# A change to a kernel

A Trainium2 kernel in raw Bass. Each change is traced through the code before it is run; then its result is given, and at the end why.

## The inputs

From the reference program:

~~~python
kernel_name = 'mk_decoder_postln_d1_seqx_r8_7aa371'
~~~

The reference program's inputs, by name, type and shape:

~~~text
x: float32 [2, 256, 256]
ctx_512: float32 [2, 512, 64]
L0_attn_Wq_down: float32 [64, 256]
L0_attn_bq_down: float32 [64]
L0_attn_Wkv_down: float32 [64, 256]
L0_attn_bkv_down: float32 [64]
L0_attn_Wq_up: float32 [128, 64]
L0_attn_bq_up: float32 [128]
L0_attn_Wk_up: float32 [128, 64]
L0_attn_bk_up: float32 [128]
L0_attn_Wv_up: float32 [256, 64]
L0_attn_bv_up: float32 [256]
L0_attn_Wo: float32 [256, 256]
L0_attn_bo: float32 [256]
L0_xattn_Wq: float32 [2048, 256]
L0_xattn_w_kc_q: float32 [16, 128, 192]
L0_xattn_w_kc_kv: float32 [16, 128, 64]
L0_xattn_W_qr: float32 [16, 192, 64]
L0_xattn_W_kr: float32 [16, 64, 64]
L0_xattn_Wo: float32 [256, 2048]
L0_ffn_gate: float32 [8, 256]
L0_ffn_expert_bias: float32 [8]
L0_ffn_w1: float32 [8, 128, 256]
L0_ffn_w2: float32 [8, 256, 128]
L0_ffn_w3: float32 [8, 128, 256]
L0_ffn_shared_w1: float32 [128, 256]
L0_ffn_shared_w2: float32 [256, 128]
L0_ffn_shared_w3: float32 [128, 256]
~~~

## The kernel

This version passes the check below. Parts that the changes do not touch are left out, as marked.

~~~python
from contextlib import ExitStack
import concourse.bass as bass
from concourse import mybir
F32 = mybir.dt.float32
F32R = mybir.dt.float32r
BF16 = mybir.dt.bfloat16
ACT = mybir.ActivationFunctionType
ALU = mybir.AluOpType
AX = mybir.AxisListType
P = 128
D = 256
T = 512
NT = T // P
SEQ = 256
NH = 16
HD = 16
NQUAD = NH // 4
NPAIR = NH // 2
LK = 512
DC = 64
NKC = LK // P
NE = 8
EPS = 1e-5
KROWS = 3 * HD
NUNIT = 2 * NPAIR
NGRP = 2 * NQUAD
ALAG = 2
LAG = 2
NQ = 2 * LAG + 1
def decoder_layer(nc, x, ctx, Wq_down, bq_down, Wkv_down, bkv_down, Wq_up, bq_up, Wk_up, bk_up, Wv_up,
# ... lines 31 to 33 left out
    with stack:
        def sb(name, shape, dt=F32, scope=stack):
            return scope.enter_context(nc.sbuf_tensor(name, shape, dt))
        def sem(name):
            return stack.enter_context(nc.semaphore(name))
        cx = ExitStack()
        rs = sb("rs", [P, T], scope=cx)
        wos_nat = sb("wos_nat", [P, 2, D], scope=cx)
        lat = sb("lat", [P, T], scope=cx)
        rtmp = sb("rtmp", [P, 2, T], scope=cx)
# ... lines 44 to 49 left out
        cx.close()
        probs = sb("probs", [P, 2, NKC, 512])
        ident = sb("ident", [P, P])
        identb = sb("identb", [P, P], BF16)
# ... lines 54 to 59 stand in the diff
        xT = x1T
        M_sb = sb("M_sb", [P, 2, NPAIR, P])
# ... lines 62 to 68 stand in the diff
        rstd = sb("rstd", [P, 3, NT, 2])
        early = ExitStack()
        ca = ExitStack()
        dense = sb("dense", [P, 2, 2, T], scope=ca)
        dhi = sb("dhi", [P, 2, 2, T], F32R, scope=ca)
        dlo = sb("dlo", [P, 2, 2, T], F32R, scope=ca)
        rc = sb("rc", [P, T], scope=ca)
        ca.close()
# ... lines 77 to 86 stand in the diff
        wq = sb("wq", [P, NH, D], scope=early)
        wcq = sb("wcq", [P, NH, 192], scope=early)
        wqr0 = sb("wqr0", [P, NH, DC], scope=early)
# ... lines 90 to 95 stand in the diff
        wkr = sb("wkr", [P, NPAIR, P], scope=early)
        bo_row = sb("bo_row", [P, D], scope=early)
        bv_row = sb("bv_row", [P, D], scope=early)
        bias_d = sb("bias_d", [P, 1], scope=early)
        bias_u = sb("bias_u", [P, 4], scope=early)
        mneg = sb("mneg", [P, 2, 2, 4], scope=early)
        mhi = sb("mhi", [P, 2, 2, 4], F32R, scope=early)
        msplit = sb("msplit", [P, 2, 2, 4, 2], scope=early)
        mT = sb("mT", [8, 2, SEQ], F32R, scope=early)
        kv_raw = sb("kv_raw", [P, 2 * NKC, DC], scope=early)
        kvc_sb = sb("kvc_sb", [P, NKC, DC], scope=early)
        kvs_sb = sb("kvs_sb", [P, NKC, DC], scope=early)
        kv_tmp = sb("kv_tmp", [P, 2 * NKC, DC], scope=early)
        early.close()
        late = ExitStack()
        ctxn = sb("ctxn", [P, NPAIR, T], scope=late)
        x2 = sb("x2", [P, NT, D], scope=late)
        x2T = sb("x2T", [P, 2, T], scope=late)
        y = sb("y", [P, NT, D], scope=late)
        xe = sb("xe", [P, 2, NE, 2, SEQ], BF16, scope=late)
        xs = sb("xs", [P, 4, 2, D], BF16, scope=late)
        sil = sb("sil", [P, 2, SEQ], scope=late)
        hid = sb("hid", [P, 2, SEQ], BF16, scope=late)
# ... lines 119 to 125 stand in the diff
        psums = sb("psums", [P, 2, 512], scope=late)
        xrcp = sb("xrcp", [P, 2, SEQ], scope=late)
        w1n = sb("w1n", [P, NE, D], BF16, scope=late)
        w3n = sb("w3n", [P, NE, D], BF16, scope=late)
        w2n = sb("w2n", [P, 2, NE, P], BF16, scope=late)
        w13T = sb("w13T", [P, NE, 2, 2, P], BF16, scope=late)
        sw13n = sb("sw13n", [P, 2, D], scope=late)
        sw2n = sb("sw2n", [P, 2, P], scope=late)
        sw13T = sb("sw13T", [P, 2, 2, P], scope=late)
        sw2T = sb("sw2T", [P, D], scope=late)
        gate_n = sb("gate_n", [NE, D], scope=late)
        gateT = sb("gateT", [P, 2, NE], scope=late)
        ebias = sb("ebias", [P, NE], scope=late)
        before = sb("before", [P, NE, NE], scope=late)
        gexp = sb("gexp", [P, NT, NE], scope=late)
        gsc = sb("gsc", [P, 4, NT, NE], scope=late)
        cmp = sb("cmp", [P, 2, NT, NE, NE], scope=late)
        late.close()
        ps = stack.enter_context(nc.psum_tensor("ps", [P, 8, 512], F32))
# ... lines 145 to 148 left out
        ld_bias = sem("ld_bias")
        ld_rope = sem("ld_rope")
        ld_rows = sem("ld_rows")
        ld_kv = sem("ld_kv")
        ld_wkr = sem("ld_wkr")
# ... lines 154 to 160 stand in the diff
        wd_ps = sem("wd_ps")
        wd_sb = sem("wd_sb")
# ... lines 163 to 172 left out
        half_sb = sem("half_sb")
        rot_tmp = sem("rot_tmp")
# ... lines 175 to 178 left out
        hi_sb = sem("hi_sb")
        lo_sb = sem("lo_sb")
        scratch_w = [sem(f"scratch_w{h}") for h in range(2)]
        stack_ld = [sem(f"stack_ld{h}") for h in range(2)]
# ... lines 183 to 186 left out
        mT_ps = sem("mT_ps")
        mT_sb = sem("mT_sb")
        m_ld = [sem(f"m_ld{i}") for i in range(NGRP)]
# ... lines 190 to 203 left out
        WoT_out = sem("WoT_out")
        U_ps = sem("U_ps")
        U_out = sem("U_out")
        kv_rot = sem("kv_rot")
        kvT_ps = sem("kvT_ps")
        kvT_sb = sem("kvT_sb")
# ... lines 210 to 228 left out
        xm_sb = sem("xm_sb")
# ... lines 230 to 250 left out
        up_done = sem("up_done")
        sil_sb = sem("sil_sb")
# ... lines 253 to 259 stand in the diff
        @block.sync
        def _(sp):
            sp.dma_start(x_nat[:], x_rows).then_inc(ld_x, 16)
            sp.dma_start(wd_nat[0:DC, :], Wkv_down).then_inc(ld_down, 16)
            sp.dma_start(wd_nat[DC:P, :], Wq_down).then_inc(ld_down, 16)
# ... lines 265 to 273 stand in the diff
            sp.dma_start(wkr[DC:P, :, DC:P], kr[1]).then_inc(ld_wkr, 16)
            sp.dma_start(wqr0[:], W_qr[:, 0:P, :].rearrange("h q r -> q h r")).then_inc(ld_wqr, 16)
            qr = W_qr[:, P:192, :].rearrange("(p two) q r -> two q p r", two=2)
            sp.dma_start(wqr1[0:DC, :, :], qr[0]).then_inc(ld_wqr, 16)
            sp.dma_start(wqr1[DC:P, :, :], qr[1]).then_inc(ld_wqr, 16)
            def weights(g):
                hs = slice(4 * g, 4 * g + 4)
                sp.dma_start(wq[:, hs, :], xWq.rearrange("(h k) i -> k h i", k=P)[:, hs, :]).then_inc(ld_wg[g], 16)
                sp.dma_start(wcq[:, hs, :], w_kc_q.rearrange("h k q -> k h q")[:, hs, :]).then_inc(ld_wg[g], 16)
# ... lines 283 to 305 stand in the diff
            for i in range(NGRP):
                b, g = i // NQUAD, i % NQUAD
                sp.wait_ge(mT_sb, i + 1)
                for hh in range(4):
                    h = 4 * g + hh
                    r0 = 64 * (h % 2) + KROWS
                    sp.dma_start(QS[r0:r0 + 2, h // 2, b * SEQ:(b + 1) * SEQ].bitcast(F32),
                                 mT[2 * hh:2 * hh + 2, i % 2, :].bitcast(F32)).then_inc(m_ld[i], 16)
            sp.wait_ge(M_out, NPAIR)
            sp.wait_ge(U_out, NPAIR)
            sp.wait_ge(exp_sb, 4 * NGRP)
# ... lines 317 to 320 left out
            sp.dma_start(ebias[:], expert_bias.rearrange("(a e) -> a e", a=1).broadcast_to([P, NE])).then_inc(ld_sh, 16)
# ... lines 322 to 326 left out
        @block.gpsimd
        def _(pool):
            g = nc.gpsimd
            pool.dma_start(kv_raw[:], ctx.rearrange("b (j p) c -> p (b j) c", p=P)).then_inc(ld_kv, 16)
            pool.dma_start(kvc_sb[:], kv_c).then_inc(ld_kv, 16)
            pool.dma_start(kvs_sb[:], kv_s).then_inc(ld_kv, 16)
            g.memset(ident[:], 0.0).then_inc(consts, 1)
            pool.wait_ge(consts, 1)
# ... lines 335 to 345 stand in the diff
            g.memset(V1[:, :, :, HD:HD + 1], 1.0).then_inc(v_init, 1)
            pool.wait_ge(ld_wos, 16)
            for c in range(2):
                g.tensor_copy(WoP_nat[:, c, :, 0:HD],
                              wos_nat[:, c, :].rearrange("p (h r) -> p h r", r=HD)).then_inc(wop_pad, 1)
            g.memset(sel[:], 0.0).then_inc(consts, 1)
            pool.wait_ge(consts, 6)
            g.affine_select(out=sel[:].rearrange("p (g r) -> p g r", g=4), in_=sel[:].rearrange("p (g r) -> p g r", g=4),
                            pattern=[[-32, 4], [0, 32]], compare_op=ALU.not_equal, fill=1.0,
                            base=-HD, channel_multiplier=1).then_inc(consts, 1)
            g.tensor_copy(identb[:], ident[:]).then_inc(consts, 1)
            pool.wait_ge(ld_kv, 48)
            for b in range(2):
                bs = slice(NKC * b, NKC * b + NKC)
                H = DC // 2
                g.tensor_tensor(kv_tmp[:, bs, 0:H], kv_raw[:, bs, H:DC], kvs_sb[:, :, 0:H], ALU.mult).then_inc(kv_rot, 1)
                g.tensor_tensor(kv_tmp[:, bs, H:DC], kv_raw[:, bs, 0:H], kvs_sb[:, :, H:DC], ALU.mult).then_inc(kv_rot, 1)
                g.tensor_tensor(kv_dup[:, bs, 0, :], kv_raw[:, bs, :], kvc_sb[:], ALU.mult).then_inc(kv_rot, 1)
                pool.wait_ge(kv_rot, 5 * b + 3)
                g.tensor_tensor(kv_dup[:, bs, 0, :], kv_dup[:, bs, 0, :], kv_tmp[:, bs, :], ALU.add).then_inc(kv_rot, 1)
                pool.wait_ge(kv_rot, 5 * b + 4)
                g.tensor_copy(kv_dup[:, bs, 1, :], kv_dup[:, bs, 0, :]).then_inc(kv_rot, 1)
            pool.wait_ge(ld_rows, 32)
            pool.wait_ge(xT_ps, 2)
            for t in range(NT):
                g.tensor_tensor(x_nat[:, t, :], x_nat[:, t, :], bo_row[:], ALU.add).then_inc(xbo, 1)
# ... lines 372 to 379 left out
            pool.wait_ge(exp_sb, 4 * NGRP)
            pool.wait_ge(M_out, NPAIR)
            pool.wait_ge(U_out, NPAIR)
# ... lines 383 to 388 left out
            g.affine_select(out=before[:], in_=before[:], pattern=[[1, NE], [-1, NE]], compare_op=ALU.is_gt, fill=0.0,
                            base=0, channel_multiplier=0).then_inc(const2, 1)
            for n in range(NUNIT + LAG - 1):
                m = n - LAG
                if m >= 0:
                    s = m % 2
                    pool.wait_ge(xexp_sb, NKC * m + 2)
# ... lines 396 to 398 left out
                    for kc in range(2, NKC):
                        pool.wait_ge(xexp_sb, NKC * m + kc + 1)
# ... lines 401 to 406 left out
                if n == NPAIR + LAG + 2:
                    reciprocal_root(1, 0)
                if n == NPAIR + LAG + 3:
                    reciprocal_root(1, 1)
            reciprocal_root(1, 2)
            reciprocal_root(1, 3)
# ... lines 413 to 418 stand in the diff
                return ps[:, k, :]
            pe.wait_ge(consts, 2)
            pe.wait_ge(ld_x, 16)
            for c in range(2):
                for t in range(NT):
                    mm = pe.transpose(ps[:, c, t * P:(t + 1) * P], x_nat[:, t, c * P:(c + 1) * P], ident[:])
                mm.then_inc(xT_ps, 1)
            pe.wait_ge(ld_down, 32)
            for c in range(2):
                mm = pe.transpose(ps[:, 2, c * P:(c + 1) * P], wd_nat[:, c * P:(c + 1) * P], ident[:])
            mm.then_inc(wd_ps, 1)
            pe.wait_ge(ld_up, 48)
            pe.transpose(ps[:, 3, 0:P], wu_nat[:], ident[:])
            for c in range(2):
                mm = pe.transpose(ps[0:DC, 3, P + c * P:2 * P + c * P], wv_nat[:, c, :], ident[:])
# ... lines 434 to 441 left out
            for g in range(4):
                for c in range(2):
                    mm = pe.transpose(ps[:, 4 + g // 2, (g % 2) * D + c * P:(g % 2) * D + (c + 1) * P],
                                      WoP_nat[:, c, 4 * g:4 * g + 4, :].rearrange("p h r -> p (h r)"), ident[:])
# ... lines 446 to 448 left out
            for kq in range(2):
                rows = slice(DC * kq, DC * kq + DC)
                pe.matmul(bank(2 * kq), WuT[rows, :], lat[rows, :], start=True, stop=True).then_inc(up_ps, 1)
                for s in range(2):
                    mm = pe.matmul(ps[DC * s:DC * s + DC, 2 * kq + 1, :], WuT[rows, DC * (1 - s):DC * (1 - s) + DC],
# ... lines 454 to 459 left out
            mm.then_inc(v_ps, 1)
            pe.wait_ge(ld_wkr, 32)
# ... lines 462 to 474 stand in the diff
                n = 4 * i + j
                if n == 0:
# ... lines 477 to 483 stand in the diff
                    h = 4 * g + hp + 2 * k
                    r0 = 64 * (h % 2)
                    mm = pe.matmul(ps[:, n % 2, k * SEQ:(k + 1) * SEQ], QS[r0:r0 + KROWS, h // 2, t * P:(t + 1) * P],
                                   KS[r0:r0 + KROWS, h // 2, b * SEQ:(b + 1) * SEQ], start=True, stop=True)
# ... lines 488 to 494 stand in the diff
                mm.then_inc(mT_ps, 1)
            def attn_exp(i, j):
                b, g = i // NQUAD, i % NQUAD
                h = 4 * g + j
                n = 4 * i + j
                r0 = 64 * (h % 2)
                if j == 0:
                    pe.wait_ge(m_ld[i], 64)
                if n >= 2:
                    pe.wait_ge(exp_sb, n - 1)
                for kc in range(2):
                    mm = pe.matmul(ps[:, 2 + n % 2, kc * SEQ:(kc + 1) * SEQ],
                                   KS[r0:r0 + KROWS + 2, h // 2, b * SEQ + kc * P:b * SEQ + (kc + 1) * P],
                                   QS[r0:r0 + KROWS + 2, h // 2, b * SEQ:(b + 1) * SEQ], start=True, stop=True)
                mm.then_inc(exp_ps, 1)
            def attn_pv(i):
                b, g = i // NQUAD, i % NQUAD
# ... lines 512 to 526 left out
            def attn_proj(t, o, gs):
                pe.wait_ge(cn_sb, NQUAD * (t // 2 + 1))
# ... lines 529 to 532 left out
            def normed_T(k, src, t, bank_no):
                pe.wait_ge(norm_sb[k], t + 1)
                for c in range(2):
                    mm = pe.transpose(ps[:, bank_no, c * P:(c + 1) * P], src[:, t, c * P:(c + 1) * P], ident[:])
# ... lines 537 to 551 left out
                                   start=True, stop=True)
                mm.then_inc(C_ps, 1)
# ... lines 554 to 560 stand in the diff
                                          wo[:, c, (2 * p + k) * P:(2 * p + k + 1) * P], ident[:])
                mm.then_inc(WoT_ps, 1)
            def step_D(p):
# ... lines 564 to 566 left out
                for k in range(2):
                    o = ps[DC * k:DC * k + DC, 6, D:2 * D]
                    pe.matmul(o, wqr0[:, 2 * p + k, :], C_sb[:, k, :], start=True, stop=False)
                    mm = pe.matmul(o, wqr1[DC * k:DC * k + DC, p, :], C_sb[DC * k:DC * k + DC, 2, :], start=False, stop=True)
                mm.then_inc(D_ps, 1)
            def step_U(p):
                pe.wait_ge(WoT_out, p + 1)
                for k in range(2):
                    mm = pe.matmul(ps[DC * k:DC * k + DC, 5, 0:D], wckv[:, 2 * p + k, :], WoT_sb[:, k, :],
                                   start=True, stop=True)
                mm.then_inc(U_ps, 1)
            def step_M(p):
                pe.wait_ge(D_out, p + 1)
                pe.wait_ge(U_out, p + 1)
                for c in range(2):
                    mm = pe.matmul(ps[:, 5, D + c * P:D + (c + 1) * P], D_sb[:, c * P:(c + 1) * P], wkrT[:, p, :],
# ... lines 583 to 588 stand in the diff
                        attn_max(i, j)
                    if i >= ALAG:
                        attn_exp(i - ALAG, j)
                    if i >= ALAG + 1 and j == 0:
                        attn_pv(i - ALAG - 1)
                    if i >= ALAG + 1 and j == 2:
                        attn_sum(i - ALAG - 1)
                    if i == NGRP and j < 2:
                        if j == 0:
                            pe.wait_ge(max_sb, 4 * NGRP)
# ... lines 599 to 608 stand in the diff
                    pe.wait_ge(nT_sb[0], 2)
                    pe.wait_ge(D_out, NPAIR)
                    pe.wait_ge(M_out, NPAIR)
                if n == NPAIR:
                    pe.wait_ge(nT_sb[0], 4)
# ... lines 614 to 620 stand in the diff
            def xmax(n, r):
                b = n // NPAIR
                hh, qt = r // 2, r % 2
                u = 4 * n + r
                s = n % NQ
# ... lines 626 to 630 left out
                q = slice(qt * P, qt * P + P)
                o = bank(u % 2)
                pe.matmul(o, QA[:, s, hh, q], KA[:, b * LK:(b + 1) * LK], start=True, stop=False)
                pe.matmul(o, QB[0:DC, s, hh, q], KB[0:DC, b * LK:(b + 1) * LK],
                          start=False, stop=True).then_inc(xmax_ps, 1)
# ... lines 636 to 652 stand in the diff
                o = bank(2 + u % 2)
                pe.matmul(o, KA[:, k0:k0 + P], QA[:, s, :, :], start=True, stop=False)
                pe.matmul(o, KB[:, k0:k0 + P], QB[:, s, :, :], start=False, stop=True).then_inc(xexp_ps, 1)
            def xsum(n):
                if n == NUNIT - 1:
                    pe.wait_ge(xlast_sb, NKC - 1)
                else:
                    pe.wait_ge(xadd_sb, 3 * n + 3)
                for hh in range(2):
                    mm = pe.matmul(ps[DC * hh:DC * hh + DC, 4 + n % 2, SEQ:2 * SEQ], ones64[:],
                                   psums[:, n % 2, hh * SEQ:(hh + 1) * SEQ], start=True, stop=True)
                mm.then_inc(xsum_done, 1)
            def xpv(n, kc):
                b = n // NPAIR
                pe.wait_ge(xexp_sb, NKC * n + kc + 1)
                if kc == 0 and n >= 2:
                    pe.wait_ge(ctxn_sb, n - 1)
                for hh in range(2):
                    mm = pe.matmul(ps[DC * hh:DC * hh + DC, 4 + n % 2, 0:SEQ], kv_dup[:, NKC * b + kc, 0, :],
                                   probs[:, n % 2, kc, hh * SEQ:(hh + 1) * SEQ], start=(kc == 0), stop=(kc == NKC - 1))
# ... lines 673 to 707 left out
            def out_proj(t, p):
                o = ps[:, 7, 0:SEQ] if t < 2 else ps[:, t - 2, 0:SEQ]
                pe.wait_ge(ctxn_sb, NPAIR * (t // 2) + p + 1)
# ... lines 711 to 714 left out
                if t >= 2 and p == 0:
                    pe.wait_ge(xmax_sb, 4 * NUNIT)
                mm = pe.matmul(o, ctxn[:, p, t * P:(t + 1) * P], U_sb[:, p, :], start=(p == 0), stop=(p == NPAIR - 1))
                if p == NPAIR - 1:
# ... lines 719 to 725 left out
                                       start=(c == 0), stop=(c == 1))
                mm.then_inc(gate_ps, 1)
# ... lines 728 to 734 stand in the diff
                    pe.wait_ge(xe_sb, q - 1)
                pe.wait_ge(xs_sb, q + 1)
# ... lines 737 to 741 left out
            def up(q):
                b, e = q // (NE + 1), q % (NE + 1) - 1
                if q < 2:
                    pe.wait_ge(ctxn_sb, NUNIT - 1 + q)
# ... lines 746 to 757 left out
            def down(q):
                b, e = q // (NE + 1), q % (NE + 1) - 1
                pe.wait_ge(hid_sb, q + 1)
                if q == 0:
                    pe.wait_ge(xexp_sb, NKC * NUNIT)
# ... lines 763 to 773 left out
            for n in range(NUNIT + LAG + 1):
                for r in range(4):
# ... lines 776 to 785 left out
                    if n in (1, 2) and r >= 2:
                        if n == 1 and r == 2:
                            pe.wait_ge(mT_sb, NGRP)
                            pe.wait_ge(WoT_out, NPAIR)
# ... lines 790 to 860 left out
                    down(NE + 1 + e)
            down(2 * NE + 1)
# ... lines 863 to 878 stand in the diff
            a.activation(WuT[:], ps[:, 3, 0:P], ACT.Copy).then_inc(wu_sb, 1)
            a.activation(WvT[:], ps[0:DC, 3, P:3 * P], ACT.Copy).then_inc(wu_sb, 1)
            act.wait_ge(lat_ps, 1)
            act.wait_ge(ld_bias, 8 * 16)
            a.activation(lat[:], ps[:, 6, :], ACT.Identity, bias=bias_d[:, 0:1]).then_inc(lat_sb, 1)
            for kq in range(2):
                act.wait_ge(up_ps, 2 * kq + 1)
                a.activation(dense[:, kq, 0, :], ps[:, 2 * kq, :], ACT.Identity,
                             bias=bias_u[:, 2 * kq:2 * kq + 1]).then_inc(half_sb, 1)
                act.wait_ge(half_sb, kq + 1)
                a.activation(dhi[:, kq, 0, :], dense[:, kq, 0, :], ACT.Copy).then_inc(hi_sb, 1)
            for kq in range(2):
# ... lines 891 to 904 stand in the diff
                if j == 0 and i >= 2:
                    act.wait_ge(pv_done, i - 1)
                a.activation(probs[:, i % 2, j, :], ps[:, 2 + n % 2, :], ACT.Exp, scale=0.25).then_inc(exp_sb, 1)
            def step_C(p):
# ... lines 909 to 911 left out
                a.activation(C_sb[:].rearrange("p a b -> p (a b)"),
                             ps[:, 5:7, :].rearrange("p a b -> p (a b)")[:, 0:3 * D], ACT.Copy).then_inc(C_out, 1)
            def step_WoT(p):
# ... lines 915 to 917 left out
                a.activation(WoT_sb[:].rearrange("p a b -> p (a b)"), ps[:, 7, :], ACT.Copy).then_inc(WoT_out, 1)
            def step_D(p):
# ... lines 920 to 922 left out
                a.activation(D_sb[:], ps[:, 6, D:2 * D], ACT.Copy).then_inc(D_out, 1)
            def step_U(p):
                act.wait_ge(U_ps, p + 1)
                a.activation(U_sb[:, p, :], ps[:, 5, 0:D], ACT.Copy).then_inc(U_out, 1)
            def step_M(p):
                act.wait_ge(M_ps, p + 1)
                a.activation(M_sb[:, :, p, :], ps[:, 5, D:2 * D].rearrange("p (c m) -> p c m", c=2), ACT.Copy).then_inc(M_out, 1)
            steps = [step_C, step_WoT, step_D, step_U, step_M]
            def attn_ct(i):
                b, g = i // NQUAD, i % NQUAD
                act.wait_ge(pv_done, i + 1)
                a.activation(CT[:, g, b * SEQ:(b + 1) * SEQ], ps[:, 4, 0:SEQ], ACT.Copy).then_inc(ct_sb, 1)
            def normed_T(k, dst, t, bank_no):
# ... lines 936 to 941 stand in the diff
                        attn_exp(i - ALAG, j)
                    if i >= ALAG + 1 and j == 0:
# ... lines 944 to 956 stand in the diff
                    for hh in range(2):
                        h = slice(DC * hh, DC * hh + DC)
                        o = h if rows == 0 else slice(DC * (1 - hh), DC * (1 - hh) + DC)
                        a.activation(QA[o, n % NQ, hh, :], ps[h, 6, 0:SEQ], ACT.Copy).then_inc(qhi_sb, 1)
            def xexp(n, kc):
                u = NKC * n + kc
# ... lines 963 to 967 left out
            def expert_weights(m):
# ... lines 969 to 971 left out
                if m % 2 == 0:
                    a.activation(w13T[:, e, :, :, :].rearrange("p a b c -> p (a b c)"), o[:, 0:4 * P], ACT.Copy).then_inc(ew_sb, 1)
                else:
                    a.activation(w2T[:, e, :], o[:, 0:2 * P], ACT.Copy).then_inc(ew_sb, 1)
            def shared_weights(r):
                act.wait_ge(shw_ps, r + 1)
                if r < 2:
                    a.activation(sw13T[:, r].rearrange("p b c -> p (b c)"), ps[:, 7, 0:SEQ], ACT.Copy).then_inc(shw_sb, 1)
                elif r == 2:
                    a.activation(sw2T[:], ps[:, 7, 0:SEQ], ACT.Copy).then_inc(shw_sb, 1)
                else:
                    a.activation(gateT[:].rearrange("p a b -> p (a b)"), ps[:, 7, 0:2 * NE], ACT.Copy).then_inc(shw_sb, 1)
            def gate_exp(b, o):
                act.wait_ge(gate_ps, b + 1)
                a.activation(gexp[:, 2 * b:2 * b + 2].rearrange("p a b -> p (a b)"), o[:, 0:2 * NE], ACT.Exp,
                             scale=-1.0).then_inc(gexp_sb, 1)
            def scaled_T(q):
                act.wait_ge(xeT_ps, q + 1)
                a.activation(xe[:, q // NE, q % NE].rearrange("p c q -> p (c q)"),
                             ps[:, 6 + q % 2, 0:SEQ].bitcast(BF16), ACT.Copy).then_inc(xe_sb, 1)
            def silu(q):
                act.wait_ge(up_done, q + 1)
# ... lines 994 to 999 stand in the diff
                for r in range(4):
                    if LAG <= n < NUNIT + LAG:
                        xexp(n - LAG, r)
                    if r == 1 and n + 2 < NUNIT:
                        query_hi(n + 2)
                    if n == 0 and r == 0:
                        attn_ct(NGRP - 1)
# ... lines 1007 to 1017 left out
                        gate_exp(0, ps[:, 7, 0:SEQ])
                    if n >= NUNIT + 1:
# ... lines 1020 to 1026 stand in the diff
            normed_T(1, x2T, 3, 1)
            silu(4)
            gate_exp(1, ps[:, 0, :])
# ... lines 1030 to 1034 left out
                silu(NE + 2 + e)
                if e + 2 < NE:
                    scaled_T(NE + e + 2)
# ... lines 1038 to 1043 stand in the diff
            v.tensor_copy(WdT[:].rearrange("p a b -> p (a b)"), ps[:, 2, 0:D]).then_inc(wd_sb, 1)
            dve.wait_ge(wop_ps, 1)
            v.tensor_copy(WoPT[:].rearrange("p a b -> p (a b)"), ps[:, 4:6, :].rearrange("p a b -> p (a b)")).then_inc(wop_sb, 1)
            dve.wait_ge(ld_bias, 8 * 16)
            dve.wait_ge(ld_rope, 32)
            for kq in range(2):
                dve.wait_ge(hi_sb, kq + 1)
                v.tensor_tensor(dlo[:, kq, 0, :], dense[:, kq, 0, :], dhi[:, kq, 0, :].bitcast(F32), ALU.subtract).then_inc(lo_sb, 1)
                dve.wait_ge(up_ps, 2 * kq + 2)
                if kq == 1:
                    dve.wait_ge(rot_sb, 1)
                v.scalar_tensor_tensor(out=rtmp[:, 0, :], in0=ps[:, 2 * kq + 1, :], scalar=bias_u[:, 2 * kq + 1:2 * kq + 2],
                                       in1=rs[:], op0=ALU.add, op1=ALU.mult).then_inc(rot_tmp, 1)
                v.tensor_tensor(rtmp[:, 1, :], dense[:, kq, 0, :], rc[:], ALU.mult).then_inc(rot_tmp, 1)
                dve.wait_ge(rot_tmp, 2 * kq + 2)
                v.tensor_tensor(dense[:, kq, 1, :], rtmp[:, 0, :], rtmp[:, 1, :], ALU.add).then_inc(rot_sb, 1)
            dve.wait_ge(v_ps, 1)
            dve.wait_ge(ld_rows, 32)
# ... lines 1062 to 1068 left out
            for kq in range(2):
                dve.wait_ge(hi_sb, 2 + kq + 1)
                v.tensor_tensor(dlo[:, kq, 1, :], dense[:, kq, 1, :], dhi[:, kq, 1, :].bitcast(F32), ALU.subtract).then_inc(lo_sb, 1)
            dve.wait_ge(kvT_sb, 1)
            v.tensor_tensor(KA[DC:P, :], ps[DC:P, 0:2, :].rearrange("p a b -> p (a b)"), KA[DC:P, :].bitcast(F32),
                            ALU.subtract).then_inc(kvT_lo, 1)
            def attn_norm(i):
                b, g = i // NQUAD, i % NQUAD
                dve.wait_ge(sum_ps, i + 1)
                if i >= 1:
                    dve.wait_ge(cn_sb, i)
                v.reciprocal(rcp[:], ps[:, 4, SEQ:2 * SEQ]).then_inc(rcp_sb, 1)
                dve.wait_ge(rcp_sb, i + 1)
                c = slice(b * SEQ, (b + 1) * SEQ)
                v.tensor_tensor(CN[:, g, c], CT[:, g, c], rcp[:], ALU.mult).then_inc(cn_sb, 1)
            def norm_stats(k, t, src, base):
# ... lines 1085 to 1088 left out
                v.tensor_tensor(resid[:, t, :], src, base[:, t, :], ALU.add).then_inc(r_sb[k], 1)
# ... lines 1090 to 1093 left out
            def norm_apply(k, t, dst):
                dve.wait_ge(rstd_sb[k], t + 1)
                v.tensor_scalar(dst[:, t, :], resid[:, t, :], mv[:, k, t, 0:1], rstd[:, k, t, 1:2], ALU.subtract,
                                ALU.mult).then_inc(norm_sb[k], 1)
            for i in range(NGRP + ALAG):
                if i == NGRP + 1:
                    for t in range(2):
                        norm_apply(0, t, x1)
                for j in range(4):
                    if i < NGRP:
# ... lines 1104 to 1106 left out
                        if j == 0 and i >= 2:
                            dve.wait_ge(msplit_sb, i - 1)
# ... lines 1109 to 1116 stand in the diff
                        dve.wait_ge(mT_ps, i - 1)
                    v.tensor_copy(mhi[:, i % 2], mneg[:, i % 2]).then_inc(mhi_sb, 1)
                    dve.wait_ge(mhi_sb, i + 1)
# ... lines 1120 to 1125 stand in the diff
                        norm_stats(0, t, ps[:, t, 0:D], x_nat)
            def query_lo(n):
                for hh in range(2):
                    dve.wait_ge(qhi_sb, 4 * n + 4)
                    h = slice(DC * hh, DC * hh + DC)
                    v.tensor_tensor(QB[0:DC, n % NQ, hh, :], ps[h, 6, 0:SEQ], QA[h, n % NQ, hh, :].bitcast(F32),
                                    ALU.subtract).then_inc(qlo_sb, 1)
            def xmax(n, r):
                u = 4 * n + r
                hh, qt = r // 2, r % 2
                dve.wait_ge(xmax_ps, u + 1)
                v.tensor_reduce(xmneg[:, n % 4, qt, hh:hh + 1], ps[:, u % 2, :], AX.X, ALU.max,
# ... lines 1138 to 1158 left out
            def routing(b):
# ... lines 1160 to 1168 left out
                v.tensor_tensor(gsc[:, 2, ts], gsc[:, 1, ts], ebias[:].unsqueeze(1).broadcast_to([P, 2, NE]), ALU.add).then_inc(route[b], 1)
# ... lines 1170 to 1177 left out
                v.tensor_tensor(cmp[:, 1, ts], cmp[:, 1, ts], before[:].unsqueeze(1).broadcast_to([P, 2, NE, NE]), ALU.mult).then_inc(route[b], 1)
# ... lines 1179 to 1197 left out
            for n in range(NUNIT + LAG + 2):
# ... lines 1199 to 1233 left out
                if n == NUNIT + 1:
                    for kc in range(1, NKC):
                        dve.wait_ge(xexp_sb, NKC * (NUNIT - 1) + kc + 1)
                        if kc == 1:
                            dve.wait_ge(xsum_done, NUNIT - 2)
# ... lines 1239 to 1245 left out
            def hidden(q):
                dve.wait_ge(sil_sb, q + 1)
                b, e = q // (NE + 1), q % (NE + 1) - 1
                dst = hsh[:, b, :] if e < 0 else hid[:, q % 2, :]
                if q >= 2:
                    dve.wait_ge(down_done, q - 1)
                v.tensor_tensor(dst, sil[:, q % 2, :], ps[:, 4 + q % 2, SEQ:2 * SEQ], ALU.mult).then_inc(hid_sb, 1)
# ... lines 1253 to 1283 left out
def rotary_tables():
    import numpy as np
    half = np.arange(0, DC, 2, dtype=np.float32) / np.float32(DC)
# ... lines 1287 to 1311 left out
~~~

## The check

Each version is built for the chip and then run in the instruction-level simulator with its race detector on. The run must end, and the outputs must be finite and agree with the reference within bounds. A version can fail by a data race, a semaphore race, a deadlock, NaN or inf, wrong values, a read of memory that it has not written, or a refusal by the build. The simulator fills memory that was never written with NaN and refuses most reads of bytes that still belong to an earlier tile.

## Change 1, to the kernel above

~~~diff
--- before.py
+++ after.py
@@ -54,6 +54,7 @@
         ones64 = sb("ones64", [P, DC])
         eps_col = sb("eps_col", [P, 1])
         mhalf = sb("mhalf", [P, 1])
+        own_rows = sb("own_rows", [4, 2])
         x_nat = sb("x_nat", [P, NT, D])
         x1 = sb("x1", [P, NT, D])
         x1T = sb("x1T", [P, 2, T])
@@ -62,7 +63,7 @@
         U_sb = sb("U_sb", [P, NPAIR, D])
         kv_dup = sb("kv_dup", [P, 2 * NKC, 2, DC])
         KA = sb("KA", [P, 2 * LK], F32R)
-        KB = sb("KB", [DC + 2, 2 * LK], F32R)
+        KB = sb("KB", [DC + 4, 2 * LK], F32R)
         resid = sb("resid", [P, NT, D])
         stats = sb("stats", [P, NT, 6])
         mv = sb("mv", [P, 3, NT, 2])
@@ -77,10 +78,6 @@
         CT = sb("CT", [P, NQUAD, T], scope=early)
         CN = sb("CN", [P, NQUAD, T], scope=early)
         rcp = sb("rcp", [P, SEQ], scope=early)
-        C_sb = sb("C_sb", [P, 3, D], scope=early)
-        D_sb = sb("D_sb", [P, D], scope=early)
-        WoT_sb = sb("WoT_sb", [P, 2, D], scope=early)
-        wkrT = sb("wkrT", [P, NPAIR, P], scope=early)
         V1 = sb("V1", [P, NT, NH, 32], scope=early)
         WoPT = sb("WoPT", [P, 4, D], scope=early)
         sel = sb("sel", [P, P], scope=early)
@@ -90,6 +87,10 @@
         wqr1 = sb("wqr1", [P, NPAIR, DC], scope=early)
         wo = sb("wo", [P, 2, NH * P], scope=early)
         wckv = sb("wckv", [P, NH, DC], scope=early)
+        C_sb = sb("C_sb", [P, 3, D], scope=early)
+        D_sb = sb("D_sb", [P, D], scope=early)
+        WoT_sb = sb("WoT_sb", [P, 2, D], scope=early)
+        wkrT = sb("wkrT", [P, NPAIR, P], scope=early)
         WoP_nat = sb("WoP_nat", [P, 2, NH, 32], scope=early)
         QS = sb("QS", [P, NPAIR, T], F32R, scope=early)
         KS = sb("KS", [P, NPAIR, T], F32R, scope=early)
@@ -119,7 +120,7 @@
         hsh = sb("hsh", [P, 2, SEQ], scope=late)
         w2T = sb("w2T", [P, NE, D], BF16, scope=late)
         QA = sb("QA", [P, NQ, 2, SEQ], F32R, scope=late)
-        QB = sb("QB", [DC + 2, NQ, 2, SEQ], F32R, scope=late)
+        QB = sb("QB", [DC + 4, NQ, 2, SEQ], F32R, scope=late)
         xmneg = sb("xmneg", [P, 4, 2, 2], scope=late)
         xmhi = sb("xmhi", [P, 4, 2, 2], F32R, scope=late)
         xmsplit = sb("xmsplit", [P, 4, 2, 2, 2], scope=late)
@@ -154,7 +155,9 @@
         ld_wg = [sem(f"ld_wg{g}") for g in range(4)]
         ld_wqr = sem("ld_wqr")
         consts = sem("consts")
+        mask_set = sem("mask_set")
         zeros_ready = sem("zeros_ready")
+        ones_ready = sem("ones_ready")
         xT_ps = sem("xT_ps")
         xT_act = sem("xT_act")
         xT_dve = sem("xT_dve")
@@ -253,7 +256,7 @@
         hid_sb = sem("hid_sb")
         down_done = sem("down_done")
         stored = sem("stored")
-        scratch = nc.dram_tensor("head_scratch", [2, 2, 2, P, T], F32, kind="Internal").ap()
+        scratch = nc.dram_tensor("head_scratch", [2, 2, NPAIR, KROWS, T], F32, kind="Internal").ap()
         block = stack.enter_context(nc.Block())
         x_rows = x.rearrange("b (u p) d -> p (b u) d", p=P)
         wo_view = xWo.rearrange("(c p) n -> p c n", p=P)
@@ -265,9 +268,19 @@
             sp.dma_start(wu_nat[:, 0:DC], Wk_up).then_inc(ld_up, 16)
             sp.dma_start(wu_nat[:, DC:P], Wq_up).then_inc(ld_up, 16)
             sp.dma_start(wv_nat[:], Wv_up.rearrange("(c p) l -> p c l", p=P)).then_inc(ld_up, 16)
+            bd = bkv_down.rearrange("(p a) -> p a", a=1)
+            sp.dma_start(bias_d[0:DC, :], bd).then_inc(ld_bias, 16)
+            sp.dma_start(bias_d[DC:P, :], bq_down.rearrange("(p a) -> p a", a=1)).then_inc(ld_bias, 16)
+            for k, bias in enumerate([bk_up, bq_up]):
+                v = bias.rearrange("(p a) -> p a", a=1)
+                sp.dma_start(bias_u[:, 2 * k:2 * k + 1], v).then_inc(ld_bias, 16)
+                sp.dma_start(bias_u[0:DC, 2 * k + 1:2 * k + 2], v[DC:P]).then_inc(ld_bias, 16)
+                sp.dma_start(bias_u[DC:P, 2 * k + 1:2 * k + 2], v[0:DC]).then_inc(ld_bias, 16)
             sp.dma_start(rc[:], rope_c).then_inc(ld_rope, 16)
             sp.dma_start(rs[:], rope_s).then_inc(ld_rope, 16)
             sp.dma_start(wos_nat[:], Wo.rearrange("(c p) n -> p c n", p=P)).then_inc(ld_wos, 16)
+            sp.dma_start(bo_row[:], bo.rearrange("(a n) -> a n", a=1).broadcast_to([P, D])).then_inc(ld_rows, 16)
+            sp.dma_start(bv_row[:], bv_up.rearrange("(a n) -> a n", a=1).broadcast_to([P, D])).then_inc(ld_rows, 16)
             sp.wait_ge(zeros_ready, 1)
             kr = W_kr.rearrange("(p two) d r -> two d p r", two=2)
             sp.dma_start(wkr[0:DC, :, 0:DC], kr[0]).then_inc(ld_wkr, 16)
@@ -283,23 +296,26 @@
                 sp.dma_start(wckv[:, hs, :], w_kc_kv.rearrange("h k d -> k h d")[:, hs, :]).then_inc(ld_wg[g], 16)
                 sp.dma_start(wo[:, :, 512 * g:512 * g + 512], wo_view[:, :, 512 * g:512 * g + 512]).then_inc(ld_wg[g], 16)
             weights(0)
-            for half in range(2):
+            def heads_out(q, half):
                 for kq in range(2):
-                    sp.wait_ge(hi_sb, 2 * half + kq + 1)
-                    sp.dma_start(scratch[half, kq, 0], dhi[:, kq, half, :].bitcast(F32)).then_inc(scratch_w[half], 16)
-                    sp.wait_ge(lo_sb, 2 * half + kq + 1)
-                    sp.dma_start(scratch[half, kq, 1], dlo[:, kq, half, :].bitcast(F32)).then_inc(scratch_w[half], 16)
-                sp.wait_ge(scratch_w[half], 64)
+                    block = [scratch[half, kq, :, HD * w:HD * w + HD, :] for w in range(3)]
+                    for w in ((0, 1), (0, 2))[kq]:
+                        q.wait_ge(hi_sb, 2 * half + kq + 1)
+                        q.dma_start(block[w], dhi[:, kq, half, :].bitcast(F32)).then_inc(scratch_w[half], 16)
+                    q.wait_ge(lo_sb, 2 * half + kq + 1)
+                    q.dma_start(block[2 - kq], dlo[:, kq, half, :].bitcast(F32)).then_inc(scratch_w[half], 16)
+            def heads_in(q, half):
+                q.wait_ge(scratch_w[half], 96)
                 if half == 0:
-                    sp.wait_ge(zeros_ready, 2)
+                    q.wait_ge(ones_ready, 1)
                 for par in range(2):
-                    for row, (kp, qp) in enumerate([(0, 0), (0, 1), (1, 0)]):
-                        r0 = 64 * par + HD * row
-                        dst = slice(4 * half, 4 * half + 4)
-                        kh = scratch[half, 0, kp].rearrange("(p two r) t -> two r p t", two=2, r=HD)
-                        qh = scratch[half, 1, qp].rearrange("(p two r) t -> two r p t", two=2, r=HD)
-                        sp.dma_start(KS[r0:r0 + HD, dst, :].bitcast(F32), kh[par]).then_inc(stack_ld[half], 16)
-                        sp.dma_start(QS[r0:r0 + HD, dst, :].bitcast(F32), qh[par]).then_inc(stack_ld[half], 16)
+                    for kq, dst in enumerate([KS, QS]):
+                        src = scratch[half, kq].rearrange("(p two) r t -> two r p t", two=2)[par]
+                        q.dma_start(dst[64 * par:64 * par + KROWS, 4 * half:4 * half + 4, :].bitcast(F32), src).then_inc(stack_ld[half], 16)
+            heads_out(sp, 0)
+            heads_out(sp, 1)
+            heads_in(sp, 0)
+            heads_in(sp, 1)
             weights(1)
             weights(2)
             weights(3)
@@ -335,11 +351,16 @@
             g.affine_select(out=ident[:], in_=ident[:], pattern=[[-1, P]], compare_op=ALU.not_equal, fill=1.0,
                             base=0, channel_multiplier=1).then_inc(consts, 1)
             g.memset(wkr[:], 0.0).then_inc(zeros_ready, 1)
-            g.memset(KS[:].bitcast(F32), 1.0).then_inc(zeros_ready, 1)
-            g.memset(KB[:].bitcast(F32), 1.0).then_inc(zeros_ready, 1)
             g.memset(ones64[:], 1.0).then_inc(consts, 1)
             g.memset(eps_col[:], EPS).then_inc(consts, 1)
             g.memset(mhalf[:], -0.5).then_inc(consts, 1)
+            g.memset(own_rows[:], 1.0).then_inc(mask_set, 1)
+            pool.wait_ge(mask_set, 1)
+            g.affine_select(out=own_rows[:], in_=own_rows[:], pattern=[[-2, 2]], compare_op=ALU.is_ge, fill=0.0,
+                            base=0, channel_multiplier=1).then_inc(mask_set, 1)
+            pool.wait_ge(mask_set, 2)
+            g.affine_select(out=own_rows[:], in_=own_rows[:], pattern=[[-2, 2]], compare_op=ALU.is_le, fill=0.0,
+                            base=-1, channel_multiplier=1).then_inc(mask_set, 1)
             g.memset(V1[:], 0.0).then_inc(v_init, 1)
             g.memset(WoP_nat[:], 0.0).then_inc(v_init, 1)
             pool.wait_ge(v_init, 2)
@@ -413,6 +434,7 @@
             for t in range(NT):
                 reciprocal_root(2, t)
         STEPS = 5
+        PRE = 8
         @block.tensor
         def _(pe):
             def bank(k):
@@ -462,13 +484,6 @@
             for p in range(NPAIR):
                 mm = pe.transpose(ps[:, 6 + p // 4, (p % 4) * P:(p % 4 + 1) * P], wkr[:, p, :], ident[:])
             mm.then_inc(wkr_ps, 1)
-            pe.wait_ge(kv_rot, 10)
-            pe.wait_ge(half_sb, 1)
-            pe.wait_ge(rot_tmp, 2)
-            for j in range(2 * NKC):
-                mm = pe.transpose(ps[:, j // NKC, (j % NKC) * P:(j % NKC + 1) * P],
-                                  kv_dup[:, j, :, :].rearrange("p s d -> p (s d)"), ident[:])
-            mm.then_inc(kvT_ps, 1)
             def attn_max(i, j):
                 b, g = i // NQUAD, i % NQUAD
                 t, hp = 2 * b + j // 2, j % 2
@@ -477,7 +492,7 @@
                     pe.wait_ge(kvT_sb, 2)
                     pe.wait_ge(kvT_lo, 1)
                 if j == 0 and i < NQUAD and g % 2 == 0:
-                    pe.wait_ge(stack_ld[g // 2], 12 * 16)
+                    pe.wait_ge(stack_ld[g // 2], 4 * 16)
                 if n >= 2:
                     pe.wait_ge(max_sb, n - 1)
                 for k in range(2):
@@ -488,7 +503,7 @@
                 mm.then_inc(max_ps, 1)
             def attn_maxT(i):
                 pe.wait_ge(msplit_sb, i + 1)
-                pe.wait_ge(WoT_out, sum(1 for k in range(4 * i + 4) if k % STEPS == 1))
+                pe.wait_ge(WoT_out, sum(1 for k in range(min(PRE + 4 * i + 6, STEPS * NPAIR)) if k % STEPS == 1))
                 for u in range(2):
                     mm = pe.transpose(ps[0:8, 7, u * P:(u + 1) * P],
                                       msplit[:, i % 2, u, :, :].rearrange("p h s -> p (h s)"), ident[:])
@@ -554,7 +569,8 @@
             def step_WoT(p):
                 if p >= 1:
                     pe.wait_ge(WoT_out, p)
-                pe.wait_ge(mT_sb, min(NGRP, (STEPS * p + 1) // 4))
+                if STEPS * p + 1 - PRE >= 6:
+                    pe.wait_ge(mT_sb, min(NGRP, (STEPS * p - 1 - PRE) // 4))
                 for k in range(2):
                     for c in range(2):
                         mm = pe.transpose(ps[:, 7, k * D + c * P:k * D + (c + 1) * P],
@@ -583,6 +599,15 @@
                                    start=True, stop=True)
                 mm.then_inc(M_ps, 1)
             steps = [step_C, step_WoT, step_D, step_U, step_M]
+            for k in range(PRE):
+                steps[k % STEPS](k // STEPS)
+            pe.wait_ge(kv_rot, 10)
+            pe.wait_ge(half_sb, 1)
+            pe.wait_ge(rot_tmp, 2)
+            for j in range(2 * NKC):
+                mm = pe.transpose(ps[:, j // NKC, (j % NKC) * P:(j % NKC + 1) * P],
+                                  kv_dup[:, j, :, :].rearrange("p s d -> p (s d)"), ident[:])
+            mm.then_inc(kvT_ps, 1)
             for i in range(NGRP + ALAG):
                 for j in range(4):
                     if i < NGRP:
@@ -599,10 +624,11 @@
                         attn_proj(j, ps[:, j, 0:D], range(NQUAD))
                     if i == NGRP + 1 and 1 <= j < 3:
                         normed_T(0, x1, j - 1, j - 1)
-                    k = 4 * i + j
-                    steps[k % STEPS](k // STEPS)
-                if i < NGRP:
-                    attn_maxT(i)
+                    k = PRE + 4 * i + j
+                    if k < STEPS * NPAIR:
+                        steps[k % STEPS](k // STEPS)
+                    if 1 <= i <= NGRP and j == 1:
+                        attn_maxT(i - 1)
             def query(n):
                 b, p = n // NPAIR, n % NPAIR
                 if n == 0:
@@ -614,7 +640,7 @@
                 if n >= 1:
                     pe.wait_ge(qlo_sb, 2 * n)
                 if n >= 3:
-                    pe.wait_ge(xm_sb, n - 2)
+                    pe.wait_ge(xm_sb, 2 * (n - 2))
                 for c in range(2):
                     mm = pe.matmul(ps[:, 6, 0:SEQ], M_sb[:, c, p, :], x1T[:, c, b * SEQ:(b + 1) * SEQ], start=(c == 0), stop=(c == 1))
                 mm.then_inc(q_ps, 1)
@@ -636,17 +662,16 @@
             def xmaxT(n):
                 pe.wait_ge(xmsplit_sb, n + 1)
                 pe.wait_ge(qlo_sb, 2 * min(NUNIT, n + 3))
-                for hh in range(2):
-                    for qt in range(2):
-                        c0 = hh * SEQ + qt * P
-                        mm = pe.transpose(ps[0:2, 6, c0:c0 + P], xmsplit[:, n % 4, qt, hh, :], ident[:])
+                for qt in range(2):
+                    mm = pe.transpose(ps[0:4, 6, qt * P:(qt + 1) * P],
+                                      xmsplit[:, n % 4, qt, :, :].rearrange("p h s -> p (h s)"), ident[:])
                 mm.then_inc(xmT_ps, 1)
             def xexp(n, kc):
                 b = n // NPAIR
                 u = NKC * n + kc
                 s = n % NQ
                 if kc == 0:
-                    pe.wait_ge(xm_sb, n + 1)
+                    pe.wait_ge(xm_sb, 2 * n + 2)
                 if u >= 2:
                     pe.wait_ge(xexp_sb, u - 1)
                 k0 = b * LK + kc * P
@@ -728,7 +753,7 @@
             def scaled_T(b, e):
                 q = NE * b + e
                 if q == 0:
-                    pe.wait_ge(xm_sb, NUNIT)
+                    pe.wait_ge(xm_sb, 2 * NUNIT)
                 if q == 1:
                     pe.wait_ge(gexp_sb, 1)
                 if q >= 2:
@@ -863,16 +888,6 @@
         @block.scalar
         def _(act):
             a = nc.scalar
-            bd = bkv_down.rearrange("(p a) -> p a", a=1)
-            act.dma_start(bias_d[0:DC, :], bd).then_inc(ld_bias, 16)
-            act.dma_start(bias_d[DC:P, :], bq_down.rearrange("(p a) -> p a", a=1)).then_inc(ld_bias, 16)
-            for k, bias in enumerate([bk_up, bq_up]):
-                v = bias.rearrange("(p a) -> p a", a=1)
-                act.dma_start(bias_u[:, 2 * k:2 * k + 1], v).then_inc(ld_bias, 16)
-                act.dma_start(bias_u[0:DC, 2 * k + 1:2 * k + 2], v[DC:P]).then_inc(ld_bias, 16)
-                act.dma_start(bias_u[DC:P, 2 * k + 1:2 * k + 2], v[0:DC]).then_inc(ld_bias, 16)
-            act.dma_start(bo_row[:], bo.rearrange("(a n) -> a n", a=1).broadcast_to([P, D])).then_inc(ld_rows, 16)
-            act.dma_start(bv_row[:], bv_up.rearrange("(a n) -> a n", a=1).broadcast_to([P, D])).then_inc(ld_rows, 16)
             act.wait_ge(xT_ps, 1)
             a.activation(xT[:, 0, :], ps[:, 0, :], ACT.Copy).then_inc(xT_act, 1)
             act.wait_ge(wu_ps, 1)
@@ -891,14 +906,8 @@
                 act.wait_ge(rot_sb, kq + 1)
                 a.activation(dhi[:, kq, 1, :], dense[:, kq, 1, :], ACT.Copy).then_inc(hi_sb, 1)
             act.wait_ge(wkr_ps, 1)
-            act.wait_ge(scratch_w[1], 64)
             a.activation(wkrT[:].rearrange("p a b -> p (a b)"), ps[:, 6:8, :].rearrange("p a b -> p (a b)"),
                          ACT.Copy).then_inc(wkr_sb, 1)
-            act.wait_ge(kvT_ps, 1)
-            a.activation(KA[:], ps[:, 0:2, :].rearrange("p a b -> p (a b)"), ACT.Copy).then_inc(kvT_sb, 1)
-            act.wait_ge(zeros_ready, 3)
-            act.wait_ge(kvT_sb, 1)
-            a.activation(KB[0:DC, :], KA[0:DC, :].bitcast(F32), ACT.Copy).then_inc(kvT_sb, 1)
             def attn_exp(i, j):
                 n = 4 * i + j
                 act.wait_ge(exp_ps, n + 1)
@@ -936,6 +945,13 @@
                 act.wait_ge(nT_ps[k], t + 1)
                 a.activation(dst[:, :, t * P:(t + 1) * P], ps[:, bank_no, 0:D].rearrange("p (c q) -> p c q", c=2),
                              ACT.Copy).then_inc(nT_sb[k], 1)
+            for k in range(PRE):
+                steps[k % STEPS](k // STEPS)
+            act.wait_ge(kvT_ps, 1)
+            a.activation(KA[:], ps[:, 0:2, :].rearrange("p a b -> p (a b)"), ACT.Copy).then_inc(kvT_sb, 1)
+            act.wait_ge(ones_ready, 2)
+            act.wait_ge(kvT_sb, 1)
+            a.activation(KB[0:DC, :], KA[0:DC, :].bitcast(F32), ACT.Copy).then_inc(kvT_sb, 1)
             for i in range(NGRP + ALAG):
                 for j in range(4):
                     if i >= ALAG:
@@ -944,13 +960,14 @@
                         attn_ct(i - ALAG - 1)
                     if i == NGRP + 1 and 1 <= j < 3:
                         normed_T(0, x1T, j - 1, j - 1)
-                    k = 4 * i + j
-                    steps[k % STEPS](k // STEPS)
-                if i < NGRP:
-                    act.wait_ge(mT_ps, i + 1)
-                    if i >= 2:
-                        act.wait_ge(m_ld[i - 2], 64)
-                    a.activation(mT[:, i % 2, :], ps[0:8, 7, 0:SEQ], ACT.Copy).then_inc(mT_sb, 1)
+                    k = PRE + 4 * i + j
+                    if k < STEPS * NPAIR:
+                        steps[k % STEPS](k // STEPS)
+                    if 1 <= i <= NGRP and j == 1:
+                        act.wait_ge(mT_ps, i)
+                        if i >= 3:
+                            act.wait_ge(m_ld[i - 3], 64)
+                        a.activation(mT[:, (i - 1) % 2, :], ps[0:8, 7, 0:SEQ], ACT.Copy).then_inc(mT_sb, 1)
             def query_hi(n):
                 act.wait_ge(q_ps, n + 1)
                 for rows in range(2):
@@ -994,6 +1011,7 @@
                 if q >= 2:
                     act.wait_ge(hid_sb, q - 1)
                 a.activation(sil[:, q % 2, :], ps[:, 4 + q % 2, 0:SEQ], ACT.Silu).then_inc(sil_sb, 1)
+            act.wait_ge(mask_set, 3)
             query_hi(0)
             query_hi(1)
             for n in range(NUNIT + LAG + 1):
@@ -1020,7 +1038,9 @@
                         scaled_T(4 * (n - NUNIT - 1) + r)
                 if n < NUNIT:
                     act.wait_ge(xmT_ps, n + 1)
-                    a.activation(QB[DC:DC + 2, n % NQ, :, :].rearrange("p a b -> p (a b)"), ps[0:2, 6, :], ACT.Copy).then_inc(xm_sb, 1)
+                    for hh in range(2):
+                        a.activation(QB[DC:DC + 4, n % NQ, hh, :], ps[0:4, 6, 0:SEQ], ACT.Copy,
+                                     scale=own_rows[0:4, hh:hh + 1]).then_inc(xm_sb, 1)
             for q in range(4):
                 silu(q)
             normed_T(1, x2T, 2, 0)
@@ -1038,6 +1058,8 @@
         @block.vector
         def _(dve):
             v = nc.vector
+            v.memset(KS[:].bitcast(F32), 1.0).then_inc(ones_ready, 1)
+            v.memset(KB[:].bitcast(F32), 1.0).then_inc(ones_ready, 1)
             dve.wait_ge(xT_ps, 2)
             v.tensor_copy(xT[:, 1, :], ps[:, 1, :]).then_inc(xT_dve, 1)
             dve.wait_ge(wd_ps, 1)
@@ -1109,8 +1131,6 @@
                         v.tensor_reduce(mneg[:, i % 2, u, hp:4:2],
                                         ps[:, n % 2, :].rearrange("p (h k) -> p h k", h=2), AX.X, ALU.max,
                                         negate=True).then_inc(max_sb, 1)
-                    if i >= ALAG + 1 and j == 2:
-                        attn_norm(i - ALAG - 1)
                 if i < NGRP:
                     dve.wait_ge(max_sb, 4 * i + 4)
                     if i >= 2:
@@ -1120,6 +1140,8 @@
                     v.tensor_copy(msplit[:, i % 2, :, :, 0], mhi[:, i % 2].bitcast(F32))
                     v.tensor_tensor(msplit[:, i % 2, :, :, 1], mneg[:, i % 2], mhi[:, i % 2].bitcast(F32),
                                     ALU.subtract).then_inc(msplit_sb, 1)
+                if i >= ALAG + 1:
+                    attn_norm(i - ALAG - 1)
                 if i == NGRP:
                     dve.wait_ge(xbo, NT)
                     for t in range(2):
~~~

### Trace

1. The diff in order.
 - Adds `own_rows [4,2]` in the main stack. `KB` grows from 66 to 68 partitions.
 - Moves `C_sb`, `D_sb`, `WoT_sb`, `wkrT` from behind `rcp` to behind `wckv`, inside `early`. `V1`, `WoPT`, `sel` and `wq` to `wckv` therefore slide to lower addresses.
 - `QB` grows to 68 partitions. New semaphores `mask_set`, `ones_ready`. DRAM `scratch` becomes `[2,2,NPAIR,KROWS,T]`.
 - Bias and row loads move from the scalar queue to the sync queue. The head round trip becomes `heads_out`/`heads_in`, counts 96 and 4*16.
 - Pool: the memsets of `KS` and `KB` leave, the mask build enters.
 - PE and ACT: the first `PRE = 8` weight steps run before the kv transposes; `attn_maxT` moves one group later; ACT loses `act.wait_ge(scratch_w[1], 64)`.
 - Cross attention: `xmaxT` makes 4 rows in bank 6; ACT writes `QB[DC:DC+4]` twice per unit, so `xm_sb` counts double.
 - DVE: memsets of `KS`/`KB` at the start; `attn_norm` moves after the split.

2. `own_rows`: after memset 1.0, the first select keeps `p - 2j >= 0`, the second keeps `p - 2j - 1 <= 0`. Row p survives in column j for p = 2j and 2j+1, so column 0 is (1,1,0,0) and column 1 is (0,0,1,1). `xmsplit[..., qt, :, :]` flattened "h s" gives row 2h+s, which matches. ACT waits `mask_set` 3 before use, and `scale=own_rows[0:4, hh:hh+1]` is a per-partition operand on the 4 input partitions. Closed.

3. `xm_sb`: two increments per unit. `xexp` waits 2n+2, `query` waits 2(n-2), `scaled_T` waits 2*NUNIT. The old values n+1, n-2, NUNIT are all doubled. `KB` rows 64..67 are ones from the DVE memset, and ACT waits `ones_ready` 2 before overwriting rows 0..63. Closed.

4. `scratch_w`: per half and kq, two `hi` writes and one `lo` write, so 6*16 = 96. `heads_in` issues 2 par × 2 = 4 loads per half, 64, which PE awaits. For kq=0 the blocks are hi, hi, lo; for kq=1 they are hi, lo, hi, as the old (0,0),(0,1),(1,0) required. The source has shape [8,16,512] against [128,512]: equal elements in equal order. Whether the builder takes unlike ranks is not settled by the printed lines; the Trainium skill does not say.

5. `attn_maxT(i-1)` at trip i, j=1 follows step index PRE+4i+1. Its wait counts step indices below PRE+4(i-1)+6 = PRE+4i+2, exactly those issued. `step_WoT(3)` is index 16, trip i=2, j=0, and waits `mT_sb` ≥ (15-8)//4 = 1; `attn_maxT(0)` ran at trip 1. The last `attn_maxT(7)` is at i=8. No cycle seen here.

6. Addresses. `ca` and `early` start at the same base, since `ca.close()` precedes `CT` and nothing is allocated between. Per-partition bytes in `ca`, all 4-byte elements:
 - `dense` 2*2*512*4 = 8192: 0..8192
 - `dhi`: 8192..16384
 - `dlo`: 16384..24576
 - `rc` 512*4: 24576..26624

 `early` before the change: `CT` 0..8192, `CN` ..16384, `rcp` ..17408, `C_sb` ..20480, `D_sb` ..21504, `WoT_sb` ..23552, `wkrT` ..27648, `V1` 27648..35840. There `V1` began beyond `rc`. The old wait `scratch_w[1]` in front of the `wkrT` write agrees with this layout: `wkrT` lay over the end of `dlo` and `rc`.

 `early` after: `CT`, `CN`, `rcp` to 17408, then `V1` (4*16*32*4 = 8192) 17408..25600, `WoPT` 25600..29696. So `V1` lies over `dlo` and the first 1024 bytes of `rc`, and `WoPT` lies over the last 1024 bytes of `rc`.

7. Are those overlaps ordered? The writers of `V1`: pool issues `g.memset(V1[:], 0.0).then_inc(v_init, 1)` early. The pool's printed waits before it are `consts` 1 and `mask_set` 1, 2, all raised by pool itself. The writer of `rc`: `sp.dma_start(rc[:], rope_c).then_inc(ld_rope, 16)`, issued before the first printed sync wait, `sp.wait_ge(zeros_ready, 1)`. Neither side waits on the other. Bytes 24576..25600 on 128 partitions are written by both. If the memset lands second, rotary cosines become zeros; if the DMA lands second, `V1` holds cosines where zero padding should be. The pool's `g.memset(V1[:, :, :, HD:HD + 1], 1.0)` hits the same bytes, again with no printed wait on `ld_rope`. Not closed: two unordered writes.

8. `WoPT` against `rc`: DVE runs `v.tensor_copy(WoPT[:]...)` after `wop_ps`, and only afterwards `dve.wait_ge(ld_rope, 32)`. The `rc` load over 25600..26624 is thus not ordered before that copy by the `ld_rope` wait. Even with the load landed first, the copy destroys the last 256 columns of `rc`, which `v.tensor_tensor(rtmp[:, 1, :], dense[:, kq, 0, :], rc[:], ALU.mult)` then reads.

9. `dlo` against `V1`: DVE writes `dlo[:, kq, 0, :]`, at 16384..18432 and 20480..22528, after `hi_sb`. Pool's `V1` memset covers 17408 onward. A wait of DVE on `v_init` may stand in a left-out line near the V1 fill, but the `dlo` half 0 writes stand before it with only `hi_sb`. Later, `dlo[:, kq, 1, :]` goes to 18432..20480 and 22528..24576, after the printed `v_ps` wait where the values are taken. Those bytes are inside `V1`, so the values for attention would be lost even in a favourable order.

10. The moved `C_sb`..`wkrT` themselves now sit past 26624, clear of `ca`, so dropping ACT's `scratch_w[1]` wait is sound. That move protects these buffers while exposing `V1` and `WoPT`, for which no wait was added. The `early` total is unchanged, so `KS` and `QS` keep their addresses; `WoP_nat` likewise.

11. Weighing. The first met is the `rc` load against the pool memset of `V1`: it depends on no data, and both are issued at the start of the kernel with no ordering, so the detector should meet it on any schedule. The `WoPT` write over `rc` and the `dlo` write over `V1` follow. The forecast is a data race in SBUF.

Verdict before the run: it fails with a data race (chance of passing: 4 in 100).

### Result

The version was refused by the build.

~~~text
AssertionError: affine_select: compare_op=is_le must be one of is_gt, is_ge, is_equal, not_equal, the comparisons TENSOR_SCALAR_AFFINE_SELECT encodes (neuron-cc: NCC_IXCG808 "Unimplemented ALU opcode"); for < / <= negate base, channel_multiplier and the pattern steps and use is_gt / is_ge
  line 1331, in kernel: decoder_layer(nc, *args)
  line 343, in decoder_layer: @block.gpsimd
  line 362, in _: g.affine_select(out=own_rows[:], in_=own_rows[:], pattern=[[-2, 2]], compare_op=ALU.is_le, fill=0.0,
~~~

## Trying a fix

The build refuses the second mask select in the gpsimd block: affine_select encodes is_gt, is_ge, equal and not_equal, while the added own_rows line uses is_le. It keeps p - 2j - 1 <= 0; negating base, multiplier and step gives 1 - p + 2j >= 0, the same rows under is_ge. No other printed select uses is_le. Behind it stands the race of steps 6 to 9: V1 at 17408 to 25600 and WoPT to 29696 cover dlo and rc, which end at 26624. A tensor written only after dlo and rc are finished must fill that space. QS, 16384 bytes, is first written by heads_in, so it fits behind rcp with the total unchanged, provided sync first waits scratch_w[1] for 96, since half 0 also covers half-1 bytes of dlo.

~~~diff
--- before.py
+++ after.py
@@ -79,4 +79,5 @@
         CN = sb("CN", [P, NQUAD, T], scope=early)
         rcp = sb("rcp", [P, SEQ], scope=early)
+        QS = sb("QS", [P, NPAIR, T], F32R, scope=early)
         V1 = sb("V1", [P, NT, NH, 32], scope=early)
         WoPT = sb("WoPT", [P, 4, D], scope=early)
@@ -93,5 +94,4 @@
         wkrT = sb("wkrT", [P, NPAIR, P], scope=early)
         WoP_nat = sb("WoP_nat", [P, 2, NH, 32], scope=early)
-        QS = sb("QS", [P, NPAIR, T], F32R, scope=early)
         KS = sb("KS", [P, NPAIR, T], F32R, scope=early)
         wkr = sb("wkr", [P, NPAIR, P], scope=early)
@@ -315,4 +315,5 @@
             heads_out(sp, 0)
             heads_out(sp, 1)
+            sp.wait_ge(scratch_w[1], 96)
             heads_in(sp, 0)
             heads_in(sp, 1)
@@ -360,6 +361,6 @@
                             base=0, channel_multiplier=1).then_inc(mask_set, 1)
             pool.wait_ge(mask_set, 2)
-            g.affine_select(out=own_rows[:], in_=own_rows[:], pattern=[[-2, 2]], compare_op=ALU.is_le, fill=0.0,
-                            base=-1, channel_multiplier=1).then_inc(mask_set, 1)
+            g.affine_select(out=own_rows[:], in_=own_rows[:], pattern=[[2, 2]], compare_op=ALU.is_ge, fill=0.0,
+                            base=1, channel_multiplier=-1).then_inc(mask_set, 1)
             g.memset(V1[:], 0.0).then_inc(v_init, 1)
             g.memset(WoP_nat[:], 0.0).then_inc(v_init, 1)
~~~

The select becomes encodable and keeps the same mask. V1 now starts at 33792, clear of the early scratch, and QS is loaded only after both scratch counts reach 96, which follow every use of rc and dlo. All six half-1 stores are issued before the new wait, so it cannot block itself. The remaining risk is the eight early weight steps in PSUM banks 5 to 7, whose guards partly stand in left-out lines, and late tensors over shifted ones. Chance of passing: 58 in 100.

The patched version passed the check.

The run confirms that the select builds and that the layout with the wait is free of reported races. It did not test the `QS` move or the wait alone, nor was a chip used. The patch cures the fault and keeps the early steps, but half-0 loads no longer overlap half-1 stores. "must fill that space" is false: unused bytes would also serve, where room allows. The PSUM risk guessed at left-out guards; the check reported none.

## Why change 1 failed

The deciding rule comes from the build's message: a select may use only a comparison that its instruction encodes, and a less-than or less-or-equal test can be written by negating the base, the channel multiplier and the pattern steps and using `is_gt` or `is_ge`. Before the change the printed selects used encodable comparisons. A second rule is read from the layout, not from a run: reused bytes need an order between the old uses and the new writes. The old place of `V1`, past the end of `rc`, supplied safety without a wait.

On a chip. The build refuses this version, so no program exists and nothing reaches a chip.

The trace in hindsight. Step 2 went wrong. It computed the mask and ended "Closed" without checking `ALU.is_le` as an operand. The printed line named a comparison used in no other printed `affine_select`, which was cause to test it before its arithmetic.

Step 11 then ranked the `rc` load against the `V1` memset as "the first met". A refusal while the program is built comes before any access runs.

Step 4 left the unlike ranks of the scratch copies open; the patched version keeps those copies and passed, so they are accepted.

Smaller slips did not touch the verdict. Step 4 called the side of shape [8,16,512] the source; in `q.dma_start(block[w], dhi[:, kq, half, :].bitcast(F32))` it is the destination, and `dhi` is the [128,512] source. Step 5 wrote the wait of `step_WoT(3)` as (15-8)//4; the code has `(STEPS * p - 1 - PRE) // 4`, which is (15-1-8)//4, also 1. Step 10 said that `KS`, `QS` and `WoP_nat` keep their addresses; the unchanged total shows only that they keep their offsets inside `early`, since `own_rows` is newly allocated ahead of it.

The byte sums of step 6 hold, and so does the missing order found in step 7. Step 9 said that the half-0 writes of `dlo` stand behind `hi_sb` only, but DVE had also waited for `wop_ps`. Whether that orders them after pool's zeroing of `V1` rests on PE's wait in left-out lines. The overwriting of `V1` that step 9 describes follows from the overlap even with that order. The race forecast from them was never run alone: the patched version mended the select and the overlap together.

To carry over. When a change adds an `affine_select`, check its `compare_op` against the four encodable comparisons (`is_gt`, `is_ge`, `is_equal`, `not_equal`) before working out the mask; negating base, channel multiplier and pattern steps turns a less-or-equal test into `is_ge` and a less-than test into `is_gt`. When it also moves buffers, recount which tensors slide into their old bytes.
